# A change to a kernel

A Trainium2 kernel in raw Bass. Each change is traced through the code before it is run; then its result is given, and at the end why.

## The inputs

The reference program's inputs, by name, type and shape:

~~~text
x: float32 [8, 256, 256]
cond_64: float32 [8, 64]
fside_16xSxS_0: float32 [16, 256, 256]
mask_BxS_bk0: bool [8, 256]
L0_cond_wt: float32 [8, 256]
L0_cond_wg: float32 [8, 64]
L0_cond_w_gate: float32 [8, 256, 128]
L0_cond_w_up: float32 [8, 256, 128]
L0_cond_w_down: float32 [8, 128, 256]
L0_cond_sw_gate: float32 [256, 256]
L0_cond_sw_up: float32 [256, 256]
L0_cond_sw_down: float32 [256, 256]
L0_ffn_Wg: float32 [256, 8]
L0_ffn_bg: float32 [8]
L0_ffn_W1: float32 [8, 256, 512]
L0_ffn_b1: float32 [8, 512]
L0_ffn_W2: float32 [8, 512, 256]
L0_ffn_b2: float32 [8, 256]
L1_cond_g_in: float32 [256]
L1_cond_null_attn_bias: float32 [16]
L1_cond_Wq: float32 [256, 1024]
L1_cond_Wkv: float32 [256, 128]
L1_cond_Wo: float32 [1024, 256]
L1_cond_g_out: float32 [256]
L1_ffn_gate_w: float32 [16, 256]
L1_ffn_expert_bias: float32 [16]
L1_ffn_w1: float32 [16, 128, 256]
L1_ffn_b1: float32 [16, 128]
L1_ffn_w2: float32 [16, 256, 128]
L1_ffn_b2: float32 [16, 256]
L1_ffn_w3: float32 [16, 128, 256]
L1_ffn_b3: float32 [16, 128]
L1_ffn_sw1: float32 [256, 256]
L1_ffn_sb1: float32 [256]
L1_ffn_sw2: float32 [256, 256]
L1_ffn_sb2: float32 [256]
L1_ffn_sw3: float32 [256, 256]
L1_ffn_sb3: float32 [256]
~~~

## The kernel

This version passes the check below. Parts that the changes do not touch are left out, as marked.

~~~python
from contextlib import ExitStack
import concourse.bass as bass
from concourse import mybir
F32 = mybir.dt.float32
F16 = mybir.dt.float16
I32 = mybir.dt.int32
U32 = mybir.dt.uint32
U8 = mybir.dt.uint8
ALU = mybir.AluOpType
ACT = mybir.ActivationFunctionType
AX_X = mybir.AxisListType.X
P = 128
BATCH, SEQ, DIM = 8, 256, 256
TOKENS = BATCH * SEQ
# ... lines 15 to 23 left out
QT = SEQ // P
KEYS0, KEYS1 = 1 + P, 1 + SEQ
# ... lines 26 to 29 left out
KEYS = KEYS0 + KEYS1
# ... lines 31 to 47 left out
def wait(eng, sem, value):
    if not isinstance(value, int) or value > 0:
        eng.wait_ge(sem, value)
def steps(eng, n, body, lead, lag, first=RING, by=RING):
# ... lines 52 to 60 left out
def one(ap, i):
    return ap[:, bass.ds(i, 1), :].rearrange("p o n -> p (o n)")
class Ring:
    def __init__(self, sem, name, depth=RING, part_of=None):
# ... lines 65 to 73 left out
        self.before = list(ring.count)
# ... lines 75 to 77 left out
        self.after = list(ring.count)
# ... lines 79 to 118 left out
    def __init__(self, sem, name, kept, per_quad, x_of, hT, parts, w_in, w_out, b_in):
        self.x_of, self.hT, self.parts, self.w_in, self.w_out, self.b_in = x_of, hT, parts, w_in, w_out, b_in
        self.kept, self.per_quad = kept, per_quad
        self.h_mm = sem(f"{name}_h_mm")
        self.part_ready = sem(f"{name}_part_ready")
        self.h_leaky = sem(f"{name}_h_leaky") if b_in is None else None
        self.h_ready = sem(f"{name}_h_ready")
        self.y_mm = sem(f"{name}_y_mm")
        self.y_out = sem(f"{name}_y_out")
    def parts_after(self, i):
        return 2 * min(i + 1, KEPT) + max(0, i + 1 - KEPT)
    def gated_after(self, i):
        return self.parts_after(i) if self.b_in is None else 2 * KEPT + i + 1
class Route:
    def __init__(self, carve, region):
        self.lg, self.key, self.tmp, self.oh1, self.oh2, self.sc, self.pos, self.small = carve(region, [256] * 8)
        self.row_f, self.ends = self.small[:, 160:192], self.small[:, 112:128]
        self.both = region[:, 3 * 256:5 * 256].rearrange("p (c n) -> p c n", c=2)
class Attention:
    def __init__(self, sem, loads):
        self.loads = loads
        self.loaded = sem("c_loaded")
        self.pairs_loaded = sem("c_pairs_loaded")
        self.out_rstd = sem("c_out_rstd")
        self.x_biased = sem("c_x_biased")
        self.var_done = sem("c_var_done")
# ... lines 145 to 150 stand in the diff
        self.xn_ready = sem("c_xn_ready")
        self.xn_turned = sem("c_xn_turned")
        self.xnT_ready = sem("c_xnT_ready")
        self.kv_mm = sem("c_kv_mm")
        self.kT_ready = sem("c_kT_ready")
        self.v_ready = sem("c_v_ready")
        self.qr_mm = sem("c_qr_mm")
        self.qr_ready = sem("c_qr_ready")
        self.s_mm = sem("c_s_mm")
        self.mask_ready = sem("c_mask_ready")
        self.bm_ready = sem("c_bm_ready")
        self.score_ready = sem("c_score_ready")
        self.p_ready = sem("c_p_ready")
        self.rec_done = sem("c_rec_done")
        self.blocks_turned = sem("c_blocks_turned")
        self.blocks_stored = None
        self.blocks_loaded = None
        self.pv_mm = sem("c_pv_mm")
        self.o_ready = sem("c_o_ready")
        self.wo_mm = sem("c_wo_mm")
        self.out_raw = sem("c_out_raw")
        self.out_step = sem("c_out_step")
        self.z_step = sem("c_z_step")
        self.weighted = sem("c_weighted")
def build(nc, io):
    ctx = ExitStack()
    with ctx:
        def sb(name, shape, dt=F32):
            return ctx.enter_context(nc.sbuf_tensor(name, shape, dt))
        def sem(name):
            return ctx.enter_context(nc.semaphore(name))
# ... lines 182 to 187 left out
        x2 = sb("x2", [P, TT, DIM])
        acc = sb("acc", [P, TT, DIM])
# ... lines 190 to 197 left out
        a_xT = x2[:, :, :].rearrange("p t n -> p (t n)")
# ... lines 199 to 212 left out
        d_w13, d_w2, d_s13, d_s2, d_b13, d_b2, d_sb13, c_kT, _, d_wr = carve(
            region_bd, [8192, 4096, 1024, 512, 32, 4096, 4, KEYS1 + 1, 2 * P, DEEP * PAIR * 2 * KD * P])
# ... lines 215 to 253 left out
        (c_xn, c_xnT, c_qr, c_bm, c_sc, c_p, c_nullo, c_oT, c_mp, c_small, c_gat, c_v, c_rec) = carve(
            work, [512, 1024, 512, 4 * KEYS, 2 * KEYS, 4 * KEYS, DIM, 512, KEYS, 24, 1024, 2 * QT * DH, 4])
        c_gat = c_gat.rearrange("p (r c n) -> p r c n", r=QT, c=2)
        c_xn = c_xn.rearrange("p (i n) -> p i n", i=QT)
# ... lines 258 to 288 left out
        iota_p16 = sb("iota_p16", [P, P], F16)
        iota_t = sb("iota_t", [P, 48])
        iota_128 = sb("iota_128", [P, 48])
        token_id1 = sb("token_id1", [P, 2, TT])
        past_row = sb("past_row", [P, 48])
        rank8 = sb("rank8", [P, 16])
        not_first = sb("not_first", [P, 8, TT])
        ones_f = sb("ones_f", [P, P])
        a_wt = sb("a_wt", [P, KD, 8])
        b_wg = sb("b_wg", [P, KD, 8])
        b_bg = sb("b_bg", [P, 8])
        d_gw = sb("d_gw", [P, KD, 16])
        d_eb = sb("d_eb", [P, 16])
        condT = sb("condT", [64, BATCH])
        a_wgT = sb("a_wgT", [64, 8])
        cg = sb("cg", [64, BATCH, 8])
        lg_g = sb("lg_g", [P, BATCH, 8])
        g_in = sb("g_in", [P, KD])
        d_sb2 = sb("d_sb2", [P, DIM])
        g_out = sb("g_out", [P, DIM])
        nvb = sb("nvb", [P, DH])
        nv2 = sb("nv2", [P, 1])
        nk2 = sb("nk2", [P, 1])
        nullb = sb("nullb", [P, HEADS])
        mask8 = sb("mask8", [P, BATCH, SEQ], U8)
# ... lines 314 to 322 stand in the diff
        psHT = ctx.enter_context(nc.psum_tensor("psHT", [P, 2, 512], F32))
        psS = (psH, psHT)
        psY = ctx.enter_context(nc.psum_tensor("psY", [P, 512], F32))
        psL = ctx.enter_context(nc.psum_tensor("psL", [P, 512], F32))
        psM = ctx.enter_context(nc.psum_tensor("psM", [P, 512], F32))
        router_x = [b[:, 0:DIM].rearrange("p (k n) -> p k n", k=KD) for b in (psX, psY)]
        pair_x = [b.rearrange("p (i k n) -> p i k n", i=PAIR, k=KD) for b in (psX[:, :], psL[:, :], psHT[:, 0, :])]
        pair_h = [b.rearrange("p (i j n) -> p i j n", i=PAIR, j=2) for b in (psH[:, 0, :], psH[:, 1, :], psHT[:, 1, :])]
        pair_y = [b.rearrange("p (i n) -> p i n", i=PAIR) for b in (psY[:, :], psM[:, :])]
        ffn_x = [b[:, 0:DIM].rearrange("p (k n) -> p k n", k=KD) for b in (psX, psL)]
        ffn_h = [psH[:, 0, :], psH[:, 1, :], psHT[:, 0, :], psHT[:, 1, :]]
        quad_x = [b[:, 0:DIM].rearrange("p (k n) -> p k n", k=KD) for b in (psX, psY, psHT[:, 0, :], psHT[:, 1, :])]
        shared_y = [b[:, 0:DIM] for b in (psX, psY)]
        last_y = [b[:, 0:DIM] for b in (psX, psY, psL, psM)]
        ffn_y = [b[:, 0:DIM] for b in (psY, psM)]
        rows_x = psX[:, :].rearrange("p (k i n) -> p k i n", k=KD, i=QT)
        keys_x = psX[:, 0:SEQ]
        values_x = psX[:, SEQ:512].rearrange("p (i n) -> p i n", i=QT)
        y0_dram = nc.dram_tensor("y0_scratch", [TOKENS, DIM], F32, kind="Internal").ap()
        d_in = nc.dram_tensor("d_rows", [16 * TOKENS, ZROW], F32, kind="Internal").ap()
        blocks_dram = nc.dram_tensor("c_blocks", [4, 4, P, PIECE], F32, kind="Internal").ap()
        def by_tile(dram):
            return dram.rearrange("(t p) d -> t p d", p=P)
        def dram_tile(dram, t):
            return by_tile(dram)[bass.ds(t, 1), :, :].rearrange("o p d -> (o p) d")
# ... lines 348 to 357 left out
        def wait_slot_free(eng, use, s0, off):
            wait(eng, use.sems[off % RING], done_dmas(use, s0, off) - 16 * use.dmas)
# ... lines 360 to 391 left out
        fA = ffn("af", A.NT, 256, 1, "leaky", st=A,
                 w_in=lambda j, k, t: a_wr[:, t % (DEEP * PAIR), k * 2 * P + j * P:k * 2 * P + (j + 1) * P],
                 w_out=lambda j, e: one(a_down, e), b_in=None, b_out=None)
        fB = ffn("bf", B.NT, 512, 4, "gelu", st=B,
                 w_in=lambda j, k, r: b_w1[:, r, (k * 4 + j) * P:(k * 4 + j + 1) * P],
                 w_out=lambda j, e: b_w2[:, bass.ds(e, 1), j, :].rearrange("p o n -> p (o n)"),
                 b_in=lambda e: one(b_b1, e).unsqueeze(2).to_broadcast([P, 4, P]), b_out=lambda e: one(b_b2, e))
        fD = ffn("df", D.NT, 256, 1, "silu", st=D,
                 w_in=lambda j, k, t: d_wr[:, t % (DEEP * PAIR), k * 2 * P + j * P:k * 2 * P + (j + 1) * P],
                 w_out=lambda j, e: one(d_w2, e), b_in=lambda j, e: d_b13[:, j, bass.ds(e, 1)], b_out=lambda e: one(d_b2, e))
# ... lines 402 to 408 left out
        def d_x_of(k, q):
            both = acc[:, QUAD * q:QUAD * q + QUAD, :].rearrange("p t n -> p (t n)")
# ... lines 411 to 439 left out
        def pe_turn_tokens(pe, st, rows, t, banks, u):
            wait(pe, st.tokT_ready, t - len(banks) + 1)
# ... lines 442 to 452 left out
        def pe_router_quads(pe, st, w):
# ... lines 454 to 467 left out
            for q in range(quads + 1):
                if q < quads:
                    pe.wait_ge(x_chunk.sems[q], 16)
                for t in range(QUAD * q, min(QUAD * q + QUAD, TT)):
                    pe_turn_tokens(pe, st, acc[:, t, :], t, quad_x, t)
# ... lines 473 to 535 left out
        def pe_shared_out(pe, sh, q):
            pe.wait_ge(sh.h_ready, CHUNKS * (q + 1))
            for i in range(QUAD):
                t = QUAD * q + i
                wait(pe, sh.y_out, t - 1)
# ... lines 541 to 578 left out
        def pe_shared_rest_a(pe, sh):
# ... lines 580 to 585 left out
            def out(q):
                wait(pe, B.tokT_ready, turned_before[q])
# ... lines 588 to 604 left out
        def act_shared_keep(act, sh, i):
            c = i % CHUNKS
            act.wait_ge(sh.h_mm, i + 1)
            for n, bank in enumerate((psH, psHT)):
                part = sh.parts[:, i, n, :]
                if sh.b_in is None:
                    nc.scalar.copy(part, bank[:, c, :]).then_inc(sh.part_ready, 1)
                else:
                    nc.scalar.activation(part, bank[:, c, :], ACT.Identity, bias=sh.b_in[:, n * CHUNKS + c:n * CHUNKS + c + 1]
# ... lines 614 to 619 left out
        def act_shared_gate(act, sh, i):
# ... lines 621 to 623 left out
            nc.scalar.activation(sh.parts[:, i - KEPT, 0, :], psH[:, c, :], ACT.Silu, bias=sh.b_in[:, c:c + 1]).then_inc(sh.part_ready, 1)
        def act_shared_y(act, sh, q):
            for t in range(QUAD * q, QUAD * q + QUAD):
                act.wait_ge(sh.y_mm, t + 1)
                nc.scalar.copy(acc[:, t, :], shared_y[t % 2]).then_inc(sh.y_out, 1)
        def act_shared_rest_d(act, sh):
# ... lines 630 to 632 left out
            for own in range(SUMMED):
                for c in range(2):
                    t = TT - SUMMED + own
                    last = nc.scalar.activation(gate_diagonal(own, c), ident[:, :], ACT.Identity, scale=gates[:, c, t:t + 1])
            last.then_inc(sh.part_ready, 1)
        def act_shared_rest_a(act, sh):
            def turned(first, last):
                for t in range(first, last):
                    act.wait_ge(B.tok_turned, t + 1)
                    wait(act, B.logits_done, t - 1)
                    nc.scalar.copy(xrT[:, t % 2, :, :], router_x[t % 2]).then_inc(B.tokT_ready, 1)
# ... lines 644 to 676 left out
        def pe_ffn_pairs(pe, f):
            experts = Experts(pe, f)
            def turn(p):
                wait(pe, f.xT_ready, p - DEEP + 1)
# ... lines 681 to 685 left out
            def products_in(p):
                pe.wait_ge(f.xT_ready, p + 1)
                wait(pe, f.h_ready, p - DEEP + 1)
# ... lines 689 to 695 left out
            def products_out(p):
                pe.wait_ge(f.h_ready, p + 1)
                wait(pe, f.y_out, p - 1)
# ... lines 699 to 718 left out
        def pe_ffn_b(pe, f):
            experts = Experts(pe, f)
            def turn(s0, u):
                t = s0 + u
                pe.wait_ge(*rows_landed(f, s0, u))
                wait(pe, f.xT_ready, t - 1)
# ... lines 725 to 727 left out
            def body(s0, u):
                if live(s0, u + 1, f.n):
                    turn(s0, u + 1)
                if live(s0, u, f.n):
                    t = s0 + u
                    pe.wait_ge(f.xT_ready, t + 1)
                    wait(pe, f.h_pre, t - RING + 1)
# ... lines 735 to 740 left out
                if live(s0, u - 2, f.n):
# ... lines 742 to 744 left out
                    wait(pe, f.y_out, t - 1)
# ... lines 746 to 756 left out
        def act_router_quads(act, st):
            def logits(q):
# ... lines 759 to 761 left out
                nc.scalar.copy(logitsT[0:st.E, q % 2, :], psH[0:st.E, q % 2, :]).then_inc(logitsT_ready, 1)
            for t in range(TT):
                act.wait_ge(st.tok_turned, t + 1)
                nc.scalar.copy(a_xT[:, :, t * P:(t + 1) * P], quad_x[t % QUAD]).then_inc(st.tokT_ready, 1)
                if t >= QUAD and t % QUAD == QUAD - 1:
                    logits(t // QUAD - 1)
        def act_ffn_pairs(act, f):
# ... lines 769 to 772 left out
            def place_w(p):
                wait(act, f.h_mm, p - DEEP + 1)
                for t in f.tiles(p):
                    nc.scalar.copy(f.w_ring[:, t % (DEEP * PAIR), :], f.w_of(experts.of(t))).then_inc(f.w_ready, 1)
            def copy_x(p):
                n = len(f.tiles(p))
                act.wait_ge(f.turned, p + 1)
                wait(act, f.h_mm, p - DEEP + 1)
                nc.scalar.copy(xT[:, p % DEEP, 0:n, :, :], pair_x[p % DEEP][:, 0:n, :, :]).then_inc(f.xT_ready, 1)
            def gate(p):
                n = len(f.tiles(p))
                act.wait_ge(f.h_mm, p + 1)
                wait(act, f.y_mm, p - RING + 1)
                if f.kind == "leaky":
                    nc.scalar.mul(hT[:, p % RING, 0:n, :], pair_h[p % DEEP][:, 0:n, 0, :], 0.01).then_inc(f.h_pre, 1)
                else:
                    for t in f.tiles(p):
                        nc.scalar.activation(hT[:, p % RING, t % PAIR, :], pair_h[p % DEEP][:, t % PAIR, 0, :], ACT.Silu,
                                             bias=f.b_in(0, experts.of(t))).then_inc(f.h_pre, 1)
# ... lines 792 to 823 left out
        def act_ffn_b(act, f):
            experts = Experts(act, f)
            def copy_x(s0, o):
                t, h = s0 + o, o % 2
                act.wait_ge(f.turned, t + 1)
                wait(act, f.h_mm, t - 1)
                nc.scalar.copy(b_xT[:, h, :, :], ffn_x[h]).then_inc(f.xT_ready, 1)
# ... lines 831 to 846 left out
        def dve_ffn_b(dve, f):
            experts = Experts(dve, f)
            def body(s0, u):
                if live(s0, u, f.n):
# ... lines 851 to 853 left out
                    wait(dve, f.y_mm, t - RING + 1)
# ... lines 855 to 962 left out
        def dve_second_choice(dve, st, first):
# ... lines 964 to 970 left out
            v.tensor_tensor(sc, lg, w1[:, part].unsqueeze(2).to_broadcast([P, m, E]), ALU.subtract).then_inc(st.exp_wanted, 1)
        def dve_route(dve, st):
# ... lines 973 to 1010 left out
            done(v.tensor_tensor(base_e, end_e, nt_e, ALU.subtract))
# ... lines 1012 to 1021 left out
            done(v.tensor_tensor(slot_f, slot_f, st.rt.row_f, ALU.subtract))
# ... lines 1023 to 1061 left out
        def act_route(act, st):
            n = TT * st.E
            act.wait_ge(st.exp_wanted, 2)
            nc.scalar.activation(st.rt.sc[:, 0:n], st.rt.sc[:, 0:n], ACT.Exp, scale=0.5 if st is A else 0.2).then_inc(st.exp_done, 1)
        def act_experts(act, st):
            E = st.E
            act.wait_ge(st.known, 1)
            nc.scalar.activation(ramp[:, 0:E - 1], st.rt.ends[:, 0:E - 1], ACT.Relu, scale=-1.0 / P, bias=tile_col[:, 1:2], accum_out=ramp[:, 16:17])
            nc.scalar.activation(ramp[:, 8:8 + E - 1], st.rt.ends[:, 0:E - 1], ACT.Relu, scale=-1.0 / P, bias=tile_col[:, 0:1], accum_out=ramp[:, 17:18]
                                 ).then_inc(st.experts_known, 1)
            act.wait_ge(st.experts_known, 1)
            nc.scalar.activation(ramp[:, 18:19], ramp[:, 17:18], ACT.Identity, scale=-1.0, bias=ramp[:, 16:17]).then_inc(st.experts_known, 1)
        def act_expert_row(act, st):
            act.wait_ge(st.experts_known, 3)
            nc.scalar.copy(tile_expert[0:1, 0:st.NT], psX[0:1, 0:st.NT]).then_inc(st.experts_known, 1)
        def act_rows(act, st):
            act.wait_ge(st.known, 2)
            for q in range(FIRST_ROWS // QUAD):
                quad = eq_row[:, QUAD * q:QUAD * q + QUAD, :]
                for k in range(QUAD * q, QUAD * q + QUAD):
                    last = nc.scalar.activation(eq_row[:, k, :], iota_p16[:, :], ACT.Square, scale=-1.0, bias=st.rt.row_f[:, k:k + 1])
                last.then_inc(st.eqrow_other, 1)
                act.wait_ge(st.eqrow_other, 2 * q + 1)
                nc.scalar.activation(quad, quad, ACT.Relu, scale=-1.0, bias=1.0).then_inc(st.eqrow_other, 1)
# ... lines 1086 to 1113 left out
        def sp_load_rows(sp, st):
# ... lines 1115 to 1118 left out
            for t in range(f.n):
# ... lines 1120 to 1124 left out
                row = sp.snap(at[t % RING], min_val=0, max_val=16 * TOKENS - P)
                sp.dma_start(d_rows[:, t % ROWS, :], d_in[bass.ds(row, P), :]).then_inc(f.loaded.sems[t % ROWS], 16)
# ... lines 1127 to 1175 left out
        C = Attention(sem, 16 * 6)
        first_pair = Use(tokens_stored, 1)
        C.blocks_stored = Use(RingOf((tokens_stored, 0, 2)), NPAIR * BATCH)
        C.blocks_loaded = Use(RingOf((tokens_stored, 2, 4)), NPAIR * BATCH)
# ... lines 1180 to 1185 left out
        def pe_queries(pe, k, j, odd, b):
            if j == 0:
                pe.wait_ge(C.xnT_ready, 2 * b + 2)
            wait(pe, C.qr_ready, k)
# ... lines 1190 to 1193 left out
        def pe_scores(pe, p, j, b):
            pe.wait_ge(C.qr_ready, p + 1)
            if j == 0:
                pe.wait_ge(C.kT_ready, b + 1)
            wait(pe, C.score_ready, 2 * (p - 1))
            for i, (a, z) in enumerate(((0, KEYS0), (KEYS0, KEYS))):
                for o in range(2):
                    half = slice(DH * o, DH * o + DH)
                    last = pe.matmul(psS[j % 2][:, o, a:z], c_qr[half, j % 2, i * P:(i + 1) * P], c_kT[half, i:i + z - a],
                                     start=True, stop=True)
            last.then_inc(C.s_mm, 1)
        def pe_sum(pe, p, j, b):
# ... lines 1206 to 1208 left out
            wait(pe, C.o_ready, p)
# ... lines 1210 to 1215 left out
        def pe_out(pe, p, j, b):
            pe.wait_ge(C.o_ready, p + 1)
            if j == 0:
                wait(pe, C.out_raw, 2 * b)
# ... lines 1220 to 1223 left out
        def pe_rows(pe, b):
            pe.wait_ge(C.xn_ready, 2 * b + 2)
            wait(pe, C.v_ready, b)
            if b >= 3:
                pe.wait_ge(D.psx_read, 2 * (b - 3) + 1)
            for i in range(QT):
                for k in range(KD):
                    last = pe.transpose(rows_x[:, k, i, :], c_xn[:, i, k * P:(k + 1) * P], ident[:, :])
            last.then_inc(C.xn_turned, 1)
        def pe_kv(pe, b, odd):
            pe.wait_ge(C.xnT_ready, 2 * b + 2)
            for k in range(KD):
                pe.matmul(keys_x, c_wkk[:, k, :], c_xnT[:, odd, k, :],
# ... lines 1237 to 1241 left out
            last.then_inc(C.kv_mm, 1)
# ... lines 1243 to 1254 left out
        def pe_z_logits(pe, b, bank):
            pe.wait_ge(D.tokT_ready, b + 1)
            zT = acc[:, QT * b:QT * b + QT, :].rearrange("p i n -> p (i n)").rearrange("p (k i n) -> p k i n", k=KD, i=QT)
# ... lines 1258 to 1324 left out
                if s >= 1:
                    pe_out(pe, s - 1, (s - 1) % NPAIR, (s - 1) // NPAIR)
        def batches(eng, batch):
            for b in range(BATCH):
                batch(eng, b, b % 2, b == 0, b == BATCH - 1)
        def pe_attention(pe):
            pe_null(pe)
            pe_keep_clock(pe, 64)
            pe_rows(pe, 0)
            pe_kv(pe, 0, 0)
            pe_queries(pe, 0, 0, 0, 0)
            pe_queries(pe, 1, 1, 0, 0)
            pe_scores(pe, 0, 0, 0)
            pe_queries(pe, 2, 2, 0, 0)
            batches(pe, pe_batch)
            pairs = NPAIR * BATCH
            for j in range(NPAIR - LAG, NPAIR):
                pe_sum(pe, pairs - NPAIR + j, j, BATCH - 1)
                if j == NPAIR - LAG:
                    pe_z_logits(pe, BATCH - 2, psX)
                pe_out(pe, pairs - NPAIR + j - 1, j - 1, BATCH - 1)
            pe_out(pe, pairs - 1, NPAIR - 1, BATCH - 1)
        def act_rowsT(act, b, odd):
            act.wait_ge(C.xn_turned, b + 1)
            wait(act, C.kv_mm, b - 1)
# ... lines 1350 to 1355 stand in the diff
            for dst, src in ((c_mp[:, 1:KEYS0], m[:, 0:P]), (c_mp[:, KEYS0:KEYS - 1], m)):
                nc.scalar.activation(dst, src, ACT.Copy, scale=-HIDDEN_KEY, bias=HIDDEN_KEY).then_inc(C.mask_ready, 1)
        def act_queries(act, k, j):
            act.wait_ge(C.qr_mm, k + 1)
            wait(act, C.s_mm, k - 1)
            nc.scalar.mul(c_qr[:, j % 2, :], psY[:, 0:SEQ], -(float(DH) ** -0.5)).then_inc(C.qr_ready, 1)
        def act_exp(act, p, j, o):
            act.wait_ge(C.score_ready, 2 * p + ORDER.index(o) + 1)
            wait(act, C.blocks_turned, 3 * (p - 2) + ORDER.index(o) + 1)
            for i, (a, z) in enumerate(((0, KEYS0), (KEYS0, KEYS))):
                nc.scalar.activation(c_p[:, j % 2, o, a:z], c_sc[:, o, a:z], ACT.Exp, scale=-1.0,
                                     bias=c_min[:, o, i:i + 1], accum_out=c_sum[:, j % 2, o, i:i + 1]
                                     ).then_inc(C.p_ready, 1)
        def act_load_d(act, p):
            if p < 8:
                act.dma_start(d_w2[:, 2 * p:2 * p + 2, :], io["d_w2"][:, 2 * p:2 * p + 2, :]).then_inc(D.weights_loaded, 16)
            elif p < 12:
                dst, name = ((d_s13, "d_s13"), (d_s2, "d_s2"), (d_sb13, "d_sb13"), (d_b13, "d_b13"))[p - 8]
                act.dma_start(dst, io[name]).then_inc(D.weights_loaded, 16)
        def act_load_pairs(act, b):
            wait(act, B.combined, 2 * b)
            for i in range(QT):
                act.dma_start(c_gat[:, i, :, :], pair_rows(B, 2 * b + i)).then_inc(C.pairs_loaded, 16)
        def act_zT(act, b):
            act.wait_ge(D.tok_turned, b + 1)
            nc.scalar.copy(acc[:, QT * b:QT * b + QT, :].rearrange("p i n -> p (i n)"), psX[:, :]).then_inc(D.tokT_ready, 1)
        def act_dispatch_end(act):
            sh = D.shared
            act_shared_keep(act, sh, 0)
            act_zT(act, BATCH - 1)
            act_shared_keep(act, sh, 1)
            act_shared_keep(act, sh, 2)
            act.wait_ge(D.exp_wanted, 1)
            nc.scalar.activation(d_sel[:, :, :], d_sel[:, :, :], ACT.Sigmoid).then_inc(D.exp_done, 1)
            nc.scalar.activation(in_mv[:, :, 0], in_mv[:, :, 0], ACT.Silu).then_inc(D.exp_done, 1)
            act_shared_keep(act, sh, 3)
        def act_batch(act, b, odd, first, last):
            for j in range(NPAIR):
                p = 8 * b + j
# ... lines 1395 to 1400 stand in the diff
                    act_queries(act, p + 3, j + 3)
                if more:
                    act_exp(act, p + 1, j + 1, ORDER[1])
                act_load_d(act, p)
# ... lines 1405 to 1418 stand in the diff
            act_queries(act, 2, 2)
# ... lines 1420 to 1425 stand in the diff
                dve.wait_ge(landed, first_pair.after[0] if i == 0 else 16)
                nc.vector.scalar_tensor_tensor(out=row, in0=c_gat[:, i, 0, :], scalar=gates[:, 0, i:i + 1], in1=row,
                                               op0=ALU.mult, op1=ALU.add).then_inc(B.combine_step, 1)
                dve.wait_ge(B.combine_step, i + 1)
                nc.vector.scalar_tensor_tensor(out=row, in0=c_gat[:, i, 1, :], scalar=gates[:, 1, i:i + 1], in1=row,
                                               op0=ALU.mult, op1=ALU.add).then_inc(B.combined, 1)
                dve.wait_ge(B.combined, i + 1)
                nc.vector.bn_stats(in_stats[:, i, :], row).then_inc(C.row_step, 1)
        def dve_row_stats(dve, b):
            for i in range(QT):
                nc.vector.bn_stats(in_stats[:, i, :], one(x2[:, :, :], 2 * b + i)).then_inc(C.row_step, 1)
        def dve_row_moments(dve, b):
            for i in range(QT):
# ... lines 1439 to 1459 stand in the diff
                                           ).then_inc(C.v_ready, 1)
        def dve_scores_wait(dve, p):
            dve.wait_ge(C.s_mm, p + 1)
            dve.wait_ge(C.bm_ready, 2 * p + 2)
        def dve_scores(dve, p, j, o):
            if p > 0:
                dve.wait_ge(C.p_ready, 4 * (p - 1) + 2 * ORDER.index(o) + 2)
            for i, (a, z) in enumerate(((0, KEYS0), (KEYS0, KEYS))):
                last = nc.vector.tensor_tensor_reduce(c_sc[:, o, a:z], psS[j % 2][:, o, a:z], c_bm[:, 2 * (j % 2) + o, a:z], 1.0, -LOWEST,
                                                      ALU.add, ALU.min, c_min[:, o, i:i + 1])
            last.then_inc(C.score_ready, 1)
        def dve_sums(dve, p, j):
            dve.wait_ge(C.p_ready, 4 * p + 4)
            wait(dve, C.blocks_turned, 3 * p)
            nc.vector.reciprocal(c_rec, c_sum[:, j % 2, :, :].rearrange("p o i -> p i o")).then_inc(C.rec_done, 1)
        def dve_recs(dve, p):
            dve.wait_ge(C.rec_done, p + 1)
            for i in range(QT):
                last = nc.vector.transpose(out=c_x1[:, p % 2, :, 2 * (QT + 1) + i, :].rearrange("p b (o n) -> p b o n", o=2),
                                           in_=c_rec[:, i, :].unsqueeze(1).unsqueeze(3).to_broadcast([P, 4, 2, 16]))
            last.then_inc(C.blocks_turned, 1)
        def dve_blocks(dve, p, j, o):
            n = ORDER.index(o)
            dve.wait_ge(C.p_ready, 4 * p + 2 * n + 2)
            if p >= 2 and n == 0:
                wait_dma(dve, C.blocks_stored, 0, p - 2)
            nc.vector.transpose(out=c_x1[:, p % 2, :, (QT + 1) * o:(QT + 1) * (o + 1), :].rearrange("p b i q -> p i b q"),
                                in_=c_p[:, j % 2, o, 1:1 + BLOCK].rearrange("p (i b q) -> p i b q", b=4, q=32)).then_inc(C.blocks_turned, 1)
        def dve_o(dve, p, j):
            dve.wait_ge(C.pv_mm, p + 1)
            wait_dma(dve, C.blocks_loaded, 0, p)
            wait(dve, C.wo_mm, p - 1)
            nc.vector.tensor_tensor(c_oT[:, j % 2, :].rearrange("p (i a q) -> p i a q", i=QT, a=4),
                                    psL[:, 0:SEQ].rearrange("p (i a q) -> p i a q", i=QT, a=4),
                                    c_x2[:, p % 2, :, 2 * (QT + 1):, :].rearrange("p a i q -> p i a q"), ALU.mult).then_inc(C.o_ready, 1)
        def dve_out_raw(dve, b):
            dve.wait_ge(C.wo_mm, 8 * b + 8)
            for i in range(QT):
                nc.vector.tensor_tensor(one(acc[:, :, :], 2 * b + i), psM[:, i * DIM:(i + 1) * DIM], c_nullo, ALU.add).then_inc(C.out_raw, 1)
        def dve_out_stats(dve, b):
            for i in range(QT):
                nc.vector.bn_stats(out_stats[:, i, :], one(acc[:, :, :], 2 * b + i)).then_inc(C.out_step, 1)
        def dve_out_moments(dve, b):
            for i in range(QT):
# ... lines 1504 to 1516 stand in the diff
            ins.then_inc(D.route_step, 1)
        def dve_settled(dve):
            wait(dve, D.route_step, settled[0])
        def dve_key(dve, b, bank):
            dve.wait_ge(D.logits_done, b + 1)
            dve_settled(dve)
            logits = bank[:, 0:32].rearrange("p (i e) -> p i e", i=QT)
            settling(nc.vector.tensor_copy(t_raw, logits))
            nc.vector.tensor_tensor(t_key, logits, d_eb[:, :].unsqueeze(1).to_broadcast([P, QT, 16]), ALU.add).then_inc(D.psx_read, 1)
        t_work = t_tmp.rearrange("p (c i e) -> p c i e", c=2, i=QT)
        def per_row(ap):
            return ap.unsqueeze(2).to_broadcast([P, QT, 16])
        def dve_best(dve, b, c):
            top, tmp, rank = t_top[:, 2 * c:2 * c + 2], t_work[:, 0, :, :], rank8[:, 0:16].unsqueeze(1).to_broadcast([P, QT, 16])
            dve.wait_ge(D.psx_read, 2 * b + 1)
            dve_settled(dve)
            settling(nc.vector.tensor_reduce(top, t_key, AX_X, ALU.max))
            dve_settled(dve)
            settling(nc.vector.tensor_tensor(tmp, t_key, per_row(top), ALU.is_equal))
            dve_settled(dve)
            settling(nc.vector.tensor_tensor(tmp, tmp, rank, ALU.mult))
        def dve_onehot(dve, b, c):
            tmp, den = t_work[:, 0, :, :], t_den[:, 0:2]
            dve_settled(dve)
            settling(nc.vector.tensor_reduce(den, tmp, AX_X, ALU.max))
# ... lines 1542 to 1581 left out
        def dve_tables(dve):
# ... lines 1583 to 1600 left out
            settling(v.tensor_tensor(st, end, nt, ALU.subtract))
# ... lines 1602 to 1644 left out
            if j == 1 and b >= 3:
                dve_place(dve, b - 3, psX)
            if j == 2 and b >= 3:
                dve_dest(dve, b - 3)
            if j == 3 and b >= 3:
                dve_counted(dve, b - 3)
            if j == 4 and b >= 2:
                dve_best(dve, b - 2, 0)
            if j == 5 and b >= 2:
                dve_onehot(dve, b - 2, 0)
            if j == (5 if last else 6) and b >= 2:
                dve_best(dve, b - 2, 1)
            if j == (5 if last else 7) and b >= 2:
                dve_onehot(dve, b - 2, 1)
            if j == 6 and last:
                dve_chosen(dve, b - 2)
                dve_place(dve, b - 2, psX)
            if j == 7 and last:
                dve_dest(dve, b - 2)
                dve_counted(dve, b - 2)
        def dve_batch(dve, b, odd, first, last):
            for j in range(NPAIR):
                p = 8 * b + j
                s = p - LAG
                more = not (last and j == NPAIR - 1)
                dve_blocks(dve, p, j, ORDER[0])
# ... lines 1671 to 1676 stand in the diff
                dve_blocks(dve, p, j, ORDER[1])
                dve_sums(dve, p, j)
                dve_recs(dve, p)
                if s >= 0:
# ... lines 1681 to 1709 stand in the diff
            for a in (0, KEYS1):
                nc.vector.tensor_copy(c_kT[:, a:a + 1], nk2[:, :]).then_inc(C.kT_fixed, 1)
            dve.wait_ge(C.kT_fixed, 2)
            dve.wait_ge(x_loaded, 16)
            dve_first_batch(dve)
# ... lines 1715 to 1725 stand in the diff
                dve_scores(dve, 0, 0, o)
            batches(dve, dve_batch)
            for j in range(NPAIR - LAG, NPAIR):
                dve_o(dve, NPAIR * (BATCH - 1) + j, j)
            dve_key(dve, BATCH - 2, psX)
            dve_out_raw(dve, BATCH - 1)
            dve.wait_ge(C.out_raw, 2 * BATCH)
            dve_out_stats(dve, BATCH - 1)
            dve.wait_ge(C.out_step, 4 * BATCH - 2)
# ... lines 1735 to 1741 stand in the diff
            dve_chosen(dve, BATCH - 2)
            dve_place(dve, BATCH - 2, psM)
            dve_dest(dve, BATCH - 2)
            dve_counted(dve, BATCH - 2)
            dve_key(dve, BATCH - 1, psL)
            dve_best(dve, BATCH - 1, 0)
            dve_onehot(dve, BATCH - 1, 0)
            dve_best(dve, BATCH - 1, 1)
            dve_onehot(dve, BATCH - 1, 1)
            dve_chosen(dve, BATCH - 1)
            dve_place(dve, BATCH - 1, psM)
            dve_dest(dve, BATCH - 1)
            dve_tables(dve)
            dve_gates_d(dve)
        def pool_bm(pool, b, p, j, o):
            if j == 0 and o == ORDER[0]:
                pool.wait_ge(C.mask_ready, 2 * b + 2)
            wait(pool, C.score_ready, 2 * p + ORDER.index(o) - 3)
            pool.tensor_tensor(c_bm[:, 2 * (j % 2) + o, :], c_mp, c_bias[:, 2 * j + o, :], ALU.subtract).then_inc(C.bm_ready, 1)
        def pool_pairs_wait(pool, b, h):
            if h == 0:
                pool.wait_ge(C.pairs_loaded, 32 * b + 16)
            else:
                pool.wait_ge(C.weighted, 4 * b - 4 + h)
            if h > 0 and h % 2 == 0:
                pool.wait_ge(B.combine_step, 2 * b + h // 2)
        def pool_pairs(pool, b, h):
            if h > 0:
                i, c = divmod(h - 1, 2)
                row = one(x2[:, :, :], 2 * b + i)
                pool.tensor_tensor(row, row, c_gat[:, i, c, :], ALU.add).then_inc(B.combined if c else B.combine_step, 1)
# ... lines 1773 to 1776 left out
        def pool_row_rstd(pool, b):
            pool.wait_ge(C.var_done, b + 1)
            pool.tensor_tensor(in_rstd[:, :], in_rstd[:, :], minus_half[:, 0:QT], ALU.pow).then_inc(C.rstd_done, 1)
        def pool_add_bias(pool, b):
            for i in range(QT):
                row = one(x2[:, :, :], 2 * b + i)
                pool.tensor_tensor(row, row, d_sb2[:, :], ALU.add).then_inc(C.x_biased, 1)
        def pool_out_rstd(pool, b):
            pool.wait_ge(C.out_var, b + 1)
            pool.tensor_tensor(out_rstd[:, :], out_rstd[:, :], minus_half[:, 0:QT], ALU.pow).then_inc(C.out_rstd, 1)
        def pool_z(pool, b):
# ... lines 1788 to 1792 left out
            for i in range(QT):
                pool.tensor_tensor(d_stage[:, b % 2, 0, i, 0:DIM], acc[:, 2 * b + i, :], g_out[:, :], ALU.mult).then_inc(D.token_ready, 1)
# ... lines 1795 to 1803 left out
            if n == 0:
                pool.wait_ge(D.dest_ready, b + 1)
                pool.wait_ge(D.token_ready, 4 * b + 4)
            if n == 0 and b == 0:
                pool.wait_ge(D.zeroed, 16)
            c, i = divmod(n, QT)
            pool.indirect_dma_start(out=d_in, out_offset=bass.IndirectOffsetOnAxis(ap=t_dest[:, b % 2, n:n + 1], axis=0),
                                    in_=d_stage[:, b % 2, c, i, :], in_offset=None).then_inc(D.dispatched.sems[n], 16)
        def pool_batch(pool, b, odd, first, last):
            for j in range(NPAIR):
                p = 8 * b + j
                over = (j + 2) // NPAIR
                for n, o in enumerate(ORDER):
                    h = 2 * j + n
                    if h <= 2 * QT and not last:
                        pool_pairs_wait(pool, b + 1, h)
                    if j == 4 and n == 0:
                        pool.wait_ge(C.xn_ready, 2 * b + 2)
                    if j == 7 and n == 0 and not first:
                        pool.wait_ge(C.z_step, 2 * b)
                    if not (last and over):
                        pool_bm(pool, b + over, p + 2, (j + 2) % NPAIR, o)
                    if h <= 2 * QT and not last:
                        pool_pairs(pool, b + 1, h)
                    if j == 4 and n == 0:
# ... lines 1829 to 1835 stand in the diff
                    if j == 7 and n == 1 and not first:
                        pool_z_again(pool, b - 1)
                    if j == 7 and last:
                        pool_dispatch(pool, b - 2, 2 * n)
                        pool_dispatch(pool, b - 2, 2 * n + 1)
                if j == 3 and not last:
                    pool_row_rstd(pool, b + 1)
        def pool_biases(pool, t):
            n = t - RING - 20
            if n == 0:
                pool.wait_ge(C.loaded, C.loads)
            if n in (0, 1):
                a = (0, KEYS - 1)[n]
                pool.tensor_copy(c_bias[:, :, a:a + 1].rearrange("p h o -> p (h o)"), nullb[:, :]).then_inc(C.bias_ready, 1)
            elif n in (2, 4):
                a = (1, KEYS0 + P)[(n - 2) // 2]
                own = c_bias[:, :, a:a + P].rearrange("p h (b k) -> p h b k", b=4)
                pool.affine_select(out=own, in_=own, compare_op=ALU.is_ge, fill=-HIDDEN_KEY, base=0,
                                   pattern=[[0, HEADS], [-1, 4], [-4, 32]], channel_multiplier=1).then_inc(C.bias_ready, 1)
            elif n == 6:
                pool.memset(stage_flat, 0.0).then_inc(C.bias_ready, 1)
        def pool_attention(pool):
            for a in (0, KEYS - 1):
                pool.memset(c_mp[:, a:a + 1], 0.0).then_inc(C.bias_ready, 1)
            pool.wait_ge(C.bias_ready, 7)
# ... lines 1861 to 1866 left out
            pool.wait_ge(C.z_step, 2 * BATCH)
# ... lines 1868 to 1875 left out
        def sp_pairs(sp, b):
            wait(sp, B.combined, 2 * b)
# ... lines 1878 to 1890 left out
        def sp_load_blocks(sp, p):
            r = p % 4
            wait_dma(sp, C.blocks_stored, 0, p)
            wait(sp, C.o_ready, p - 1)
# ... lines 1895 to 1917 left out
        first = [(a_wt, "a_wt"), (condT, "condT"), (a_wgT, "a_wgT")]
# ... lines 1919 to 1925 left out
        def _(sp):
            x_tiles = io["x"].rearrange("(t p) d -> p t d", p=P)
            for q in range(TT // QUAD):
                sp.dma_start(acc[:, q * QUAD:(q + 1) * QUAD, :], x_tiles[:, q * QUAD:(q + 1) * QUAD, :]
# ... lines 1930 to 1944 left out
            sp.dma_start(x2[:, :, :], x_tiles).then_inc(x_loaded, 16)
# ... lines 1946 to 1948 left out
            bias = io["fside"].rearrange("h (i p) j -> i p h j", p=P)
            sp.dma_start(c_bias[:, :, 1:KEYS0], bias[0, :, :, 0:P]).then_inc(C.loaded, 16)
            sp.wait_ge(fB.turned, 4 * RING)
            sp.dma_start(c_bias[:, :, KEYS0:KEYS - 1], bias[1]).then_inc(C.loaded, 16)
# ... lines 1953 to 2044 left out
        def _(dve):
# ... lines 2046 to 2058 left out
            def combine_a(first, last):
                for t in range(first, last):
# ... lines 2061 to 2063 left out
                    wait(dve, B.tok_turned, t - RING + 1)
                    wait_slot_free(dve, B.token_stored, t - u, u)
                    weighted(A, 0, u, t, xr[:, u, :], acc[:, t, :]).then_inc(A.combine_step, 1)
# ... lines 2067 to 2091 left out
            def with_shared(first, last):
                for t in range(first, last):
                    dve.wait_ge(sh.y_mm, t + 1)
                    v.tensor_tensor(x2[:, t, :], x2[:, t, :], last_y[t % RING], ALU.add).then_inc(sh.y_out, 1)
            def results_last(first, last):
                for t in range(first, last):
# ... lines 2098 to 2101 left out
                    weighted(D, 0, u, t, x2[:, t, :], x2[:, t, :]).then_inc(step, 1)
                    dve.wait_ge(step, t + 1)
                    weighted(D, 1, u, t, xr[:, u, :], x2[:, t, :]).then_inc(D.combined, 1)
            def shared_last(first, last):
                for t in range(first, last):
# ... lines 2107 to 2109 left out
                    v.tensor_tensor(xr[:, u, :], x2[:, t, :], last_y[u], ALU.add).then_inc(D.combined, 1)
# ... lines 2111 to 2173 left out
def kernel(**inputs):
# ... lines 2175 to 2179 left out
    for name, a in layout(inputs).items():
        arrays[f"in_{name}"] = a
        io[name] = nc.dram_tensor(f"in_{name}", a.shape, mybir.dt.from_np(a.dtype), kind="ExternalInput").ap()
    io["out"] = nc.dram_tensor("out", (TOKENS, DIM), F32, kind="ExternalOutput").ap()
# ... lines 2184 to 2186 left out
~~~

## The check

Each version is built for the chip and then run in the instruction-level simulator with its race detector on. The run must end, and the outputs must be finite and agree with the reference within bounds. A version can fail by a data race, a semaphore race, a deadlock, NaN or inf, wrong values, a read of memory that it has not written, or a refusal by the build. The simulator fills memory that was never written with NaN and refuses most reads of bytes that still belong to an earlier tile.

## Change 1, to the kernel above

~~~diff
--- before.py
+++ after.py
@@ -145,6 +145,8 @@
         self.out_var = sem("c_out_var")
         self.row_step = sem("c_row_step")
         self.rstd_done = sem("c_rstd_done")
+        self.in_shifted = sem("c_in_shifted")
+        self.out_shifted = sem("c_out_shifted")
         self.bias_ready = sem("c_bias_ready")
         self.kT_fixed = sem("c_kT_fixed")
         self.null_mm = sem("c_null_mm")
@@ -314,9 +316,11 @@
         in_stats = sb("in_stats", [P, QT, 6])
         in_mv = sb("in_mv", [P, QT, 2])
         in_rstd = sb("in_rstd", [P, QT])
+        in_shift = sb("in_shift", [P, QT])
         out_stats = sb("out_stats", [P, QT, 6])
         out_mv = sb("out_mv", [P, QT, 2])
         out_rstd = sb("out_rstd", [P, QT])
+        out_shift = sb("out_shift", [P, QT])
         minus_half = sb("minus_half", [P, QT])
         psX = ctx.enter_context(nc.psum_tensor("psX", [P, 512], F32))
         psH = ctx.enter_context(nc.psum_tensor("psH", [P, 2, 512], F32))
@@ -1350,6 +1354,22 @@
             for k in range(KD):
                 nc.scalar.activation(c_xnT[:, odd, k, :], rows_x[:, k, :, :].rearrange("p i n -> p (i n)"), ACT.Identity,
                                      scale=g_in[:, k:k + 1]).then_inc(C.xnT_ready, 1)
+        def act_normal_rows(act, b):
+            act.wait_ge(C.in_shifted, b + 1)
+            wait(act, C.xn_turned, b)
+            for i in range(QT):
+                nc.scalar.activation(c_xn[:, i, :], one(x2[:, :, :], 2 * b + i), ACT.Identity, scale=in_rstd[:, i:i + 1],
+                                     bias=in_shift[:, i:i + 1]).then_inc(C.xn_ready, 1)
+        def act_out(act, b):
+            act.wait_ge(C.out_shifted, b + 1)
+            for i in range(QT):
+                row = one(acc[:, :, :], 2 * b + i)
+                nc.scalar.activation(row, row, ACT.Identity, scale=out_rstd[:, i:i + 1], bias=out_shift[:, i:i + 1]).then_inc(C.z_step, 1)
+        def act_k(act, b):
+            act.wait_ge(C.kv_mm, b + 1)
+            wait(act, C.s_mm, 8 * b)
+            nc.scalar.copy(c_kT[:, 1:KEYS1].rearrange("p (i b k) -> p i b k", i=QT, b=4),
+                           keys_x.rearrange("p (i k b) -> p i b k", i=QT, b=4)).then_inc(C.kT_ready, 1)
         def act_mask(act, b):
             wait(act, C.bm_ready, 16 * b)
             m = mask8[:, bass.ds(b, 1), :].rearrange("p o n -> p (o n)")
@@ -1395,6 +1415,8 @@
                 more = not (last and j == NPAIR - 1)
                 if more:
                     act_exp(act, p + 1, j + 1, ORDER[0])
+                if j == 3 and not last:
+                    act_normal_rows(act, b + 1)
                 if j == 4 and not last:
                     act_rowsT(act, b + 1, 1 - odd)
                 if not (last and j + 3 >= NPAIR):
@@ -1405,14 +1427,19 @@
                 if j == 4 and b + 2 < BATCH:
                     act_load_pairs(act, b + 2)
                 if j == 5 and not last:
+                    act_k(act, b + 1)
                     act_mask(act, b + 1)
+                if j == 6 and not first:
+                    act_out(act, b - 1)
                 if j == 2 and b >= 2:
                     act_zT(act, b - 2)
                 if j == 7 and last:
                     act_zT(act, b - 1)
         def act_attention(act):
             nc.scalar.activation(a_wgT[:, :], a_wgT[:, :], ACT.Exp)
+            act_normal_rows(act, 0)
             act_rowsT(act, 0, 0)
+            act_k(act, 0)
             act_mask(act, 0)
             act_queries(act, 0, 0)
             act_queries(act, 1, 1)
@@ -1420,6 +1447,7 @@
             for o in ORDER:
                 act_exp(act, 0, 0, o)
             batches(act, act_batch)
+            act_out(act, BATCH - 1)
         def dve_first_batch(dve):
             for i, landed in enumerate((first_pair.sems[0], C.pairs_loaded)):
                 row = x2[:, i, :]
@@ -1439,21 +1467,16 @@
                 nc.vector.bn_aggr(in_mv[:, i, :], in_stats[:, i, :]).then_inc(C.row_step, 1)
         def dve_row_variances(dve, b):
             dve.wait_ge(C.row_step, 4 * b + 4)
+            wait(dve, C.xn_ready, 2 * b)
             nc.vector.tensor_scalar(in_rstd[:, :], in_mv[:, :, 1:2].rearrange("p i o -> p (i o)"), LN_EPS, None, ALU.add
                                     ).then_inc(C.var_done, 1)
-        def dve_rows(dve, b):
+        def dve_row_shift(dve, b):
             dve.wait_ge(C.rstd_done, b + 1)
-            wait(dve, C.xn_turned, b)
-            for i in range(QT):
-                nc.vector.tensor_scalar(c_xn[:, i, :], one(x2[:, :, :], 2 * b + i), in_mv[:, i, 0:1], in_rstd[:, i:i + 1],
-                                        ALU.subtract, ALU.mult).then_inc(C.xn_ready, 1)
-        def dve_k(dve, b):
-            dve.wait_ge(C.kv_mm, b + 1)
-            wait(dve, C.s_mm, 8 * b)
-            nc.vector.tensor_copy(c_kT[:, 1:KEYS1].rearrange("p (i b k) -> p i b k", i=QT, b=4),
-                                  keys_x.rearrange("p (i k b) -> p i b k", i=QT, b=4)).then_inc(C.kT_ready, 1)
+            nc.vector.scalar_tensor_tensor(out=in_shift[:, :], in0=in_mv[:, :, 0:1].rearrange("p i o -> p (i o)"), scalar=-1.0,
+                                           in1=in_rstd[:, :], op0=ALU.mult, op1=ALU.mult).then_inc(C.in_shifted, 1)
         def dve_v(dve, b):
             dve.wait_ge(C.kv_mm, b + 1)
+            dve.wait_ge(C.kT_ready, b + 1)
             wait(dve, C.pv_mm, 8 * (b - 1))
             nc.vector.scalar_tensor_tensor(out=c_v[:, b % 2, :, :], in0=values_x[:, :, 0:DH], scalar=1.0,
                                            in1=nvb[:, :].unsqueeze(1).to_broadcast([P, QT, DH]), op0=ALU.mult, op1=ALU.subtract
@@ -1504,13 +1527,13 @@
                 nc.vector.bn_aggr(out_mv[:, i, :], out_stats[:, i, :]).then_inc(C.out_step, 1)
         def dve_out_variances(dve, b):
             dve.wait_ge(C.out_step, 4 * b + 4)
+            wait(dve, C.z_step, 2 * b)
             nc.vector.tensor_scalar(out_rstd[:, :], out_mv[:, :, 1:2].rearrange("p i o -> p (i o)"), LN_EPS, None, ALU.add
                                     ).then_inc(C.out_var, 1)
-        def dve_out(dve, b):
+        def dve_out_shift(dve, b):
             dve.wait_ge(C.out_rstd, b + 1)
-            for i in range(QT):
-                row = one(acc[:, :, :], 2 * b + i)
-                nc.vector.tensor_scalar(row, row, out_mv[:, i, 0:1], out_rstd[:, i:i + 1], ALU.subtract, ALU.mult).then_inc(C.z_step, 1)
+            nc.vector.scalar_tensor_tensor(out=out_shift[:, :], in0=out_mv[:, :, 0:1].rearrange("p i o -> p (i o)"), scalar=-1.0,
+                                           in1=out_rstd[:, :], op0=ALU.mult, op1=ALU.mult).then_inc(C.out_shifted, 1)
         settled = [0]
         def settling(ins):
             settled[0] += 1
@@ -1671,6 +1694,10 @@
                 dve_dispatch_start(dve, b, j, last)
                 if j == 0 and not first:
                     dve_v(dve, b)
+                if j == 3 and not last:
+                    dve.wait_ge(C.row_step, 4 * b + 6)
+                    dve_row_moments(dve, b + 1)
+                    dve_row_variances(dve, b + 1)
                 if more:
                     dve_scores_wait(dve, p + 1)
                     dve_scores(dve, p + 1, j + 1, ORDER[0])
@@ -1681,29 +1708,22 @@
                     dve_o(dve, s, s % NPAIR)
                 if j == 4 and not first:
                     dve_out_raw(dve, b - 1)
-                if j == 6 and not last:
-                    dve_k(dve, b + 1)
                 if j == 2 and not last:
                     dve.wait_ge(B.combined, 2 * b + 4)
                     dve_row_stats(dve, b + 1)
-                if j == 3 and not last:
-                    dve.wait_ge(C.row_step, 4 * b + 6)
-                    dve_row_moments(dve, b + 1)
                 if j == 5 and not first:
                     dve.wait_ge(C.out_step, 4 * b - 2)
                     dve_out_moments(dve, b - 1)
+                    dve_out_variances(dve, b - 1)
                 if more:
                     dve_scores(dve, p + 1, j + 1, ORDER[1])
                 if j == 4 and not first:
                     dve.wait_ge(C.out_raw, 2 * b)
                     dve_out_stats(dve, b - 1)
                 if j == 3 and not last:
-                    dve_row_variances(dve, b + 1)
-                    dve_rows(dve, b + 1)
+                    dve_row_shift(dve, b + 1)
                 if j == 5 and not first:
-                    dve_out_variances(dve, b - 1)
-                if j == 6 and not first:
-                    dve_out(dve, b - 1)
+                    dve_out_shift(dve, b - 1)
                 dve_dispatch(dve, b, j, last)
         def dve_attention(dve):
             dve.wait_ge(fB.y_out, B.NT)
@@ -1715,11 +1735,10 @@
             dve.wait_ge(C.row_step, 2)
             dve_row_moments(dve, 0)
             dve_row_variances(dve, 0)
-            dve_rows(dve, 0)
+            dve_row_shift(dve, 0)
             dve.wait_ge(C.null_mm, 1)
             nc.vector.tensor_copy(c_nullo, psM[:, 0:DIM]).then_inc(C.null_mm, 1)
             dve.wait_ge(C.null_mm, 2)
-            dve_k(dve, 0)
             dve_v(dve, 0)
             dve_scores_wait(dve, 0)
             for o in ORDER:
@@ -1735,7 +1754,7 @@
             dve_out_moments(dve, BATCH - 1)
             dve_out_variances(dve, BATCH - 1)
             dve_best(dve, BATCH - 2, 0)
-            dve_out(dve, BATCH - 1)
+            dve_out_shift(dve, BATCH - 1)
             dve_onehot(dve, BATCH - 2, 0)
             dve_best(dve, BATCH - 2, 1)
             dve_onehot(dve, BATCH - 2, 1)
@@ -1829,7 +1848,7 @@
                         pool_add_bias(pool, b)
                     if j in (4, 5) and b >= 3:
                         pool_dispatch(pool, b - 3, 2 * (j - 4) + n)
-                    if j == 6 and n == 0 and not first:
+                    if j == 5 and n == 1 and not first:
                         pool_out_rstd(pool, b - 1)
                     if j == 7 and n == 0 and not first:
                         pool_z(pool, b - 1)
~~~

### Trace

1. The hunks, in order.
   - Two semaphores are added: `in_shifted`, `out_shifted`.
   - Two SBUF tensors `in_shift` and `out_shift`, `[P, QT]`, add 8 bytes per partition each.
   - New ScalarE bodies: `act_normal_rows` (x2 → c_xn, xn_ready), `act_out` (acc in place, z_step), `act_k` (psX → c_kT, kT_ready).
   - `act_batch` calls them at j=3, 6, 5; `act_attention` calls them for batch 0 and the last batch.
   - VectorE loses `dve_rows`, `dve_k`, `dve_out`. It gains `dve_row_shift` and `dve_out_shift`, a `kT_ready` wait in `dve_v`, and `xn_ready` and `z_step` waits in the variance functions.
   - `dve_batch` moves moments and variances earlier.
   - `dve_attention` calls the new functions in its prologue and tail.
   - `pool_out_rstd` moves from j=6 n=0 to j=5 n=1.

2. Arithmetic. The old form was (x − mean)·rstd. The new shift is `scalar=-1.0`, `op0=mult`, `op1=mult` on mean and rstd, so −mean·rstd. ScalarE then computes x·rstd + shift; the Trainium skill's ScalarE page gives an ACTIVATE as func(scale·in + bias) with [128,1] pointers. The values agree up to rounding. The shapes `[P, QT]` match in all operands.

3. Do the writers of `in_rstd` and `in_shift` precede ScalarE's reads? VectorE writes the variance and raises var_done to b+1. The pool raises it to the power in place (rstd_done). `dve_row_shift` waits `C.rstd_done, b + 1`, writes in_shift and increments in_shifted. ScalarE waits `C.in_shifted, b + 1`. The chain covers both tensors, and in_mv was settled by the variance wait `row_step, 4 * b + 4`.

4. Can the next batch overwrite them too early? `dve_row_variances(b)` holds `wait(dve, C.xn_ready, 2 * b)`. For b=0 there is no wait and no earlier reader. For b=4 the count 8 means batches 0 to 3 are normalised. The pool's write and `dve_row_shift` follow that wait. in_mv is read only by VectorE, a strict FIFO, with cross-engine waits between the shift and the next bn_aggr. Closed.

5. c_xn and x2. ScalarE's write of c_xn waits `C.xn_turned, b`, so PE has finished the previous contents. The x2 rows come from B.combined, which VectorE waits at j=2 before stats that lead to in_shifted. The in-place `pool_add_bias(b)` follows `pool.wait_ge(C.xn_ready, 2 * b + 2)`. c_xn aliases FFN storage, but in_shifted 1 follows VectorE's `fB.y_out, B.NT`.

6. c_kT. `act_k(b)` waits kv_mm b+1 and s_mm 8b, so earlier score matmuls are done. Who orders columns 0 and KEYS1 before PE reads them? VectorE waits `kT_fixed, 2` before the first batch; in_shifted, xn_ready, xnT_ready, kv_mm and kT_ready follow from it. The 4-D pattern is that of the removed copy, and ScalarE may read PSUM.

7. psX bank. ScalarE reads keys_x in columns 0:256 and VectorE reads values_x in 256:512, the same bank and quadrants. The PSUM page says two engines there at once collide even on disjoint columns. `dve_v` has `dve.wait_ge(C.kT_ready, b + 1)`, raised when ScalarE's copy completes. `pe_rows` waits `C.v_ready, b`, now implying both reads. VectorE's reads of logits end before pe_rows through psx_read, 2(b−3)+1. The other psX writers lie in lines left out; values_x was already live until `dve_v`, so the lifetime is not extended.

8. Does the j=3 order cycle? ScalarE at batch b, j=3 waits in_shifted b+2. VectorE reaches row_shift after scores for 8b+4. These need s_mm 8b+5, with query 8b+4 made at ScalarE j=1, and p_ready of pair 8b+3, made at j=2. Row_shift needs the pool at the end of j=3, which waits score_ready at most 2(8b+5)+1−3 = 16b+8, pair 8b+3, made at VectorE j=2. var_done is issued before this. No loop.

9. Does `act_k` at j=5 cycle? It waits s_mm 8b+8. Scores for 8b+7 need qr_ready 8b+8, made at ScalarE j=4, and score_ready 2(8b+6), through pair 8b+5. ScalarE has already passed exp 8b+6 and query 8b+8 in that trip. VectorE at j=6 needs p_ready of pair 8b+6, already issued. The PE batch order is left out. The old `dve_k` needed kv_mm before scores 8b+7 of ORDER[1], and PE query 8b+9 needs only qr_ready 8b+9, issued before act_k. The mask follows with bm_ready 16b+16, made by the pool at j=5 before out_rstd. No loop appears.

10. Output side, j=5. VectorE writes variances (z_step 2(b−1), met by `act_out(b-2)` in the preceding batch), then scores, then out_shift, which waits out_rstd b. The pool at j=5 n=1 has first done bm with score_ready 16b+12, made by VectorE j=4. Its dispatch, for b≥3, needs dest_ready from VectorE j=2. Then out_rstd runs. ScalarE j=6 waits out_shifted b, and the pool at j=7 waits z_step 2b. The order is forward.

11. acc. Raw writes and bn_stats on VectorE precede out_shifted; ScalarE then rewrites the rows; pool_z follows z_step. out_rstd and out_shift are reused only after z_step 2b.

12. Prologue. VectorE issues row_shift(0), then dve_v(0) waits kT_ready 1. ScalarE runs normal rows, rowsT and act_k, with PE rows and kv between; neither waits for dve_v(0). c_nullo is read from psM before o_ready lets PE write psM.

13. Tail. `act_out(BATCH-1)` waits out_shifted 8. VectorE first needs logits_done 7, so tokT_ready 7 from `act_zT(6)`, issued at ScalarE j=7 of the last batch, before act_out. That needs z_step 14 from j=6. The pool's tail call of out_rstd is in lines left out and untouched.

14. Each of xn_ready, z_step and kT_ready moves wholly to ScalarE, one ordered producer. The two SBUF tensors hold 16 bytes per partition; the two more semaphores cannot be totalled from the printed lines.

15. Forecast: no fault stands. The riskiest access is ScalarE's read of psX beside VectorE's, closed by `dve.wait_ge(C.kT_ready, b + 1)`. The remaining doubt is the unseen PE order around act_k's wait.

Verdict before the run: it passes the check (chance of passing: 87 in 100).

### Result

The version passed the check. It also gave the right result on a Trainium2 chip.

## Why change 1 passed

A near version failed with a data race:

~~~text
PsumBankConflict: PSUM bank conflict (core 0): Activation READ(psX) and the earlier DVE READ(psX) both use PSUM bank 0, partitions 0-31, and nothing orders them: the earlier instruction is DVE instruction #351 and engine Activation is only synchronized with DVE instructions through #349.
[cut]
~~~

From that version to this one:

~~~diff
--- before.py
+++ after.py
@@ -1477,4 +1477,5 @@
         def dve_v(dve, b):
             dve.wait_ge(C.kv_mm, b + 1)
+            dve.wait_ge(C.kT_ready, b + 1)
             wait(dve, C.pv_mm, 8 * (b - 1))
             nc.vector.scalar_tensor_tensor(out=c_v[:, b % 2, :, :], in0=values_x[:, :, 0:DH], scalar=1.0,
~~~

The easiest place to break was psX. The change hands the keys copy to ScalarE, so `act_k` reads `keys_x` (psX columns 0:256) while VectorE's `dve_v` reads `values_x` (columns 256:512). psX is `[P, 512]` F32, 2 KiB per partition, so both lie in one bank. Both functions wait `C.kv_mm, b + 1`, which orders each after PE but not against the other. While VectorE did both reads, the bank rule, which is about two engines, did not apply to them.

The added `dve.wait_ge(C.kT_ready, b + 1)` closes this. `kT_ready` is now raised only by the ScalarE copy, so VectorE starts after that read completes. `pe_rows` waits `C.v_ready, b`, so PE's next turn of rows also follows both reads.

The near version lacks just that line. Its message names an Activation READ of psX against an earlier DVE READ of psX, bank 0, partitions 0-31, with nothing ordering them. The earlier DVE read is likely `dve_v`'s. The deciding rule is in the message and in the Trainium skill's PSUM page: two engines on one bank and quadrant collide, reads against reads and disjoint columns included.

The wait closes no cycle either: the run ended.

The trace in hindsight. Step 7 decided it, pairing the two psX reads with the `kT_ready` wait. Step 4 is false where it says "in_mv is read only by VectorE": `act_dispatch_end` has ScalarE read and write it, `nc.scalar.activation(in_mv[:, :, 0], in_mv[:, :, 0], ACT.Silu)`, after a wait on `D.exp_wanted`. Step 9 on the PE batch order, step 7 on other psX writers and step 13 on the pool's tail rested on left-out lines. The simulator pass settles the doubt about PE's order around `act_k`'s wait, and that the two added semaphores fit. The chip's right result was reported apart from the simulator's.

To carry over. When one of two same-engine reads of a PSUM bank moves to another engine, look for a wait on completion between the two reads, even if both only read and their columns are disjoint.
